# A change to a kernel

A Trainium2 kernel in raw Bass. Each change is traced through the code before it is run; then its result is given, and at the end why.

## The inputs

From the reference program:

~~~python
kernel_name = 'mk_xattn_ffn_d1_seqx_r4_6e8ebe'
~~~

The reference program's inputs, by name, type and shape:

~~~text
x: float32 [32, 128, 256]
ctx_1024: float32 [32, 128, 256]
L0_xattn_Wq: float32 [256, 256]
L0_xattn_Wk: float32 [256, 256]
L0_xattn_Wv: float32 [256, 256]
L0_xattn_Wo: float32 [256, 256]
L0_ffn_gate_w: float32 [256, 8]
L0_ffn_w1: float32 [8, 256, 1024]
L0_ffn_w2: float32 [8, 1024, 256]
~~~

## The kernel

This version passes the check below. Parts that the changes do not touch are left out, as marked.

~~~python
import math
from contextlib import ExitStack
import concourse.bass as bass
import numpy as np
from concourse import mybir
F32, F16 = mybir.dt.float32, mybir.dt.float16
I32, U32 = mybir.dt.int32, mybir.dt.uint32
ACT, ALU, AX = mybir.ActivationFunctionType, mybir.AluOpType, mybir.AxisListType
def key_block_counts(batch_blocks):
    seq, block = 512, 64
    nb = seq // block
    total = nb * nb
# ... lines 13 to 35 left out
def build(nc, x, ctxt, wq, wk, wv, wo, gate_w, w1, w2, out):
    B, S, E = x.shape
    P = 128
# ... lines 39 to 41 left out
    H = E // D
    HH = H // 2
    BLK = 64
    NX = gate_w.shape[1]
    F = w1.shape[2]
    FC = F // P
    T = B * S
    G4 = 4
# ... lines 50 to 53 left out
    LCOL = NX * TCOL
    EPS = 1e-5
    VW = D + 1
    counts = key_block_counts(S // BLK)
    PIECE = F
# ... lines 59 to 66 left out
    with ctx:
# ... lines 68 to 71 left out
        WS = sb("expert_weights", [P, (NPIECE + 1) * 2 * PIECE], F16)
        WSF = WS[:, :].bitcast(F32)
# ... lines 74 to 77 left out
        def carve(n, dt):
            size = n * (4 if dt in (F32, I32, U32) else 2)
            a = region_at[0]
            region_at[0] += size // 4
            assert region_at[0] <= 8192
            v = R[:, a:region_at[0]]
            return v if dt == F32 else v.bitcast(dt)
# ... lines 85 to 113 left out
        mv = sb("bn_mv", [P, 2, G4, 2], F32)
        sd = sb("std", [P, 2, G4], F32)
        rstd = sb("rstd", [P, 2, G4], F32)
# ... lines 117 to 128 left out
        def sems(*names):
            tag = next(phases)
            return [ctx.enter_context(nc.semaphore(f"{tag}_{n}")) for n in names]
# ... lines 132 to 147 left out
        (weights_in, gate_in, ctx_in, x_in, absmax_done, gmax_done, chain, scales_done, ident_set, ident_done,
         weights_T, weights_hi, weights_split, consts_done, gate_hi) = sems(
            "weights_in", "gate_in", "ctx_in", "x_in", "absmax_done", "gmax_done", "chain", "scales_done",
            "ident_set", "ident_done", "weights_T", "weights_hi", "weights_split", "consts_done", "gate_hi")
        with nc.Block() as block:
            @block.sync
            def _(sp):
                for n, w in enumerate((wq, wk, wv, wo)):
                    sp.dma_start(wst[:, n], w.rearrange("(c p) n -> p c n", p=P)).then_inc(weights_in, 16)
                sp.dma_start(gst, gate_w.rearrange("(c p) n -> p c n", p=P)).then_inc(gate_in, 16)
                for q in range(4):
                    b0, b1 = q * B // 4, (q + 1) * B // 4
                    sp.dma_start(ctx_all[:, b0 * E:b1 * E].rearrange("p (b e) -> p b e", e=E), ctxt[b0:b1].rearrange("b s e -> s b e")).then_inc(ctx_in, 16)
                for q in range(4):
                    b0, b1 = q * B // 4, (q + 1) * B // 4
                    sp.dma_start(xres[:, b0:b1], x[b0:b1].rearrange("b s e -> s b e")).then_inc(x_in, 16)
                sp.wait_ge(x_in, 64)
# ... lines 165 to 180 left out
            def _(dve):
# ... lines 182 to 186 left out
                nc.vector.tensor_reduce(absmax[:, 0:4], wst.rearrange("p w c n -> p w (c n)"), AX.X, ALU.max,
                                        apply_absolute_value=True).then_inc(absmax_done, 1)
                dve.wait_ge(gate_in, 16)
                nc.vector.tensor_reduce(absmax[:, WG:WG + 1], gst, AX.XY, ALU.max,
                                        apply_absolute_value=True).then_inc(absmax_done, 1)
                dve.wait_ge(ctx_in, 64)
                nc.vector.tensor_reduce(absmax[:, CTX:CTX + 1], ctx_all, AX.X, ALU.max,
                                        apply_absolute_value=True).then_inc(absmax_done, 1)
# ... lines 195 to 203 left out
                nc.vector.tensor_scalar(gT[:, 0], gst, sc[:, WG:WG + 1], None, ALU.mult).then_inc(gate_hi, 1)
                dve.wait_ge(gate_hi, 1)
                nc.vector.scalar_tensor_tensor(gT[:, 1], gst, sc[:, WG:WG + 1], gT[:, 0], ALU.mult, ALU.subtract)\
                    .then_inc(weights_split, 1)
                for n in range(4):
                    dve.wait_ge(weights_hi, n + 1)
                    nc.vector.scalar_tensor_tensor(
                        WT[:, 1, n].rearrange("p c n -> p (c n)"), psb[n][:, :], sc[:, n:n + 1],
                        WT[:, 0, n].rearrange("p c n -> p (c n)"), ALU.mult, ALU.subtract).then_inc(weights_split, 1)
# ... lines 213 to 224 left out
            def _(act):
                act.wait_ge(scales_done, 1)
                for n in range(4):
                    act.wait_ge(weights_T, n + 1)
                    nc.scalar.activation(WT[:, 0, n].rearrange("p c n -> p (c n)"), psb[n][:, :], ACT.Copy,
                                         scale=sc[:, n:n + 1]).then_inc(weights_hi, 1)
        region_at[0] = aux_at[0] = 0
        xh = [carve(G4 * E, F32).rearrange("p (b e) -> p b e", b=G4) for _ in range(2)]
        cst = carve(G4 * E, F32).rearrange("p (b e) -> p b e", b=G4)
# ... lines 234 to 241 stand in the diff
         c_copied, w_ld0, w_ld1, amx_done, w_absmax, w_gmax, wchain) = sems(
            "mv_done", "sd_done", "rstd_done", "xh_done", "x_T", "c_T", "x_hi", "x_split",
            "c_hi", "c_split", "q_mm", "k_mm", "v_mm", "q_hi", "k_hi", "v_hi", "q_split", "k_split", "v_split",
            "st_q", "st_k", "st_v", "ones_set", "bn_done", "c_copied", "w_ld0", "w_ld1", "amx_done",
            "w_absmax", "w_gmax", "wchain")
        w_ld = [w_ld0, w_ld1]
        class Group:
            def __init__(self, i, o):
                self.i, self.o = i, o
                self.g = i * 2 + o
                self.par = o % 2
                self.turn = i + o // 2
            def next(self, d):
                return Group(self.i, self.o + d)
            def exists(self):
                return not isinstance(self.g, int) or 0 <= self.g < NG
            def row(self, b):
                if isinstance(self.g, int):
                    return xres[:, self.g * G4 + b, :]
                return xres[:, bass.ds(self.g * G4 + b, 1), :].rearrange("p a e -> p (a e)")
        def groups(eng, body, drain=0):
# ... lines 263 to 269 left out
        with nc.Block() as block:
            @block.sync
            def _(sp):
                def weight(w, m, gr):
                    sp.dma_start(
                        WSF[:, bass.ds((m * NX + gr.g) * CH + PIECE, CH)].rearrange("p (c n) -> p c n", n=w.shape[2]),
                        w[bass.ds(gr.g, 1)].rearrange("a (c p) n -> p (a c) n", p=P)).then_inc(w_ld[gr.par], 16)
                def body(gr):
                    nx, g = gr.next(1), gr.g
                    if nx.exists():
                        weight(w1, 0, nx)
                    if gr.exists():
                        for w, ready, st_sem in ((0, q_split, st_q), (1, k_split, st_k)):
                            sp.wait_ge(ready, g + 1)
                            for s in range(2):
                                for c in range(EC):
                                    sp.dma_start(qkd[bass.ds(g, 1), s ^ w, :, c, w]
                                                 .rearrange("a d h m -> (a h) d m"), qk[:, w, s, c]).then_inc(st_sem, 16)
                    if nx.exists():
                        sp.wait_ge(c_T, nx.g + 1)
                        weight(w2, 1, nx)
                    if gr.exists():
                        sp.wait_ge(v_split, g + 1)
                        sp.dma_start(vd[bass.ds(g * G4, G4)].rearrange("b p n -> p b n"),
                                     vS.rearrange("p b s h v -> p b (s h v)")).then_inc(st_v, 16)
                groups(sp, body)
                sp.wait_ge(st_q, 16 * 4 * NG)
                sp.wait_ge(st_k, 16 * 4 * NG)
                sp.wait_ge(st_v, 16 * NG)
            @block.vector
            def _(dve):
                nc.vector.memset(vS[:, :, 0, :, D:VW], 1.0)
                nc.vector.memset(vS[:, :, 1, :, D:VW], 0.0).then_inc(ones_set, 1)
                def body(gr):
                    nx, g = gr.next(1), gr.g
                    if nx.exists():
                        for b in range(G4):
                            last = nc.vector.bn_stats(st[:, nx.par, b, :], nx.row(b))
# ... lines 308 to 310 left out
                        for b in range(G4):
                            last = nc.vector.bn_aggr(mv[:, nx.par, b, :], st[:, nx.par, b, :])
                        last.then_inc(mv_done, 1)
                        dve.wait_ge(sd_done, nx.g + 1)
                        nc.vector.reciprocal(rstd[:, nx.par, :], sd[:, nx.par, :]).then_inc(rstd_done, 1)
# ... lines 316 to 318 left out
                        for b in range(G4):
                            last = nc.vector.tensor_scalar(xh[nx.par][:, b, :], nx.row(b), mv[:, nx.par, b, 0:1],
                                                           rstd[:, nx.par, b:b + 1], ALU.subtract, ALU.mult)
                        last.then_inc(xh_done, 1)
                    if gr.exists():
                        for w, (hi, split, k) in enumerate(((q_hi, q_split, 2.0 ** -21), (k_hi, k_split, 2.0 ** -25))):
                            dve.wait_ge(hi, g + 1)
                            for c in range(EC):
                                last = nc.vector.scalar_tensor_tensor(qk[:, w, 1, c], psb[4 + 2 * w + c][:, :], k,
                                                                      qk[:, w, 0, c], ALU.mult, ALU.subtract)
                            last.then_inc(split, 1)
                    if nx.exists():
                        dve.wait_ge(x_hi, nx.g + 1)
                        for c in range(EC):
                            last = nc.vector.tensor_tensor(inT[:, nx.par, 0, 1, c], psb[c][:, :],
                                                           inT[:, nx.par, 0, 0, c], ALU.subtract)
                        last.then_inc(x_split, 1)
                        dve.wait_ge(c_hi, nx.g + 1)
                        for c in range(EC):
                            last = nc.vector.scalar_tensor_tensor(inT[:, nx.par, 1, 1, c], psb[2 + c][:, :],
                                                                  sc[:, CTX:CTX + 1], inT[:, nx.par, 1, 0, c],
# ... lines 340 to 350 stand in the diff
                                vS[:, b, 1, :, 0:D],
# ... lines 352 to 357 stand in the diff
                    .then_inc(w_absmax, 1)
                dve.wait_ge(w_gmax, 1)
                link = pow2_scales(dve, W1, W2 + 1, wchain, None)
                link(nc.vector.tensor_scalar(s_pre[:, :], pw[:, W1:W1 + 1], 2.0 ** -25, None, ALU.mult))
                link(nc.vector.tensor_scalar(s_hid[:, :], sc[:, W1:W1 + 1], 2.0 ** -8, None, ALU.mult))
                link(nc.vector.tensor_tensor(s_out[:, :], pw[:, W1:W1 + 1], pw[:, W2:W2 + 1], ALU.mult))
                link(nc.vector.tensor_scalar(s_out[:, :], s_out[:, :], 2.0 ** -20, None, ALU.mult))
# ... lines 365 to 368 left out
            def _(pool):
                def body(gr):
                    nx = gr.next(1)
                    if nx.exists():
                        if nx.o >= 1:
                            pool.wait_ge(c_T, nx.g)
                        nc.gpsimd.tensor_copy(cst.rearrange("p b e -> p (b e)"),
                                              ctx_all[:, bass.ds(nx.g * (G4 * E), G4 * E)]).then_inc(c_copied, 1)
                groups(pool, body)
                pool.wait_ge(w_absmax, 1)
                nc.gpsimd.partition_all_reduce(gmax[:, W1:W2 + 1], absmax[:, W1:W2 + 1], P, bass.bass_isa.ReduceOp.max)\
                    .then_inc(w_gmax, 1)
            @block.scalar
            def _(act):
                def body(gr):
                    nx, g = gr.next(1), gr.g
                    if nx.exists():
                        act.wait_ge(mv_done, nx.g + 1)
                        nc.scalar.activation(sd[:, nx.par, :], mv[:, nx.par, :, 1], ACT.Sqrt, bias=eps1[:, :],
                                             scale=2.0 ** -22).then_inc(sd_done, 1)
# ... lines 389 to 397 left out
                    if nx.exists():
# ... lines 399 to 407 left out
                        for c in range(EC):
                            last = nc.scalar.activation(inT[:, nx.par, 1, 0, c], psb[2 + c][:, :], ACT.Copy,
                                                        scale=sc[:, CTX:CTX + 1])
# ... lines 411 to 425 left out
            def _(pe):
# ... lines 427 to 433 left out
                def body(gr):
                    nx, g = gr.next(1), gr.g
                    if gr.exists():
                        pe.wait_ge(x_split, g + 1)
                        if gr.o >= 1:
                            pe.wait_ge(v_split, g)
                        project(4, WQ, inT[:, gr.par, 0]).then_inc(q_mm, 1)
                        pe.wait_ge(c_split, g + 1)
                        if gr.o >= 1:
                            pe.wait_ge(k_split, g)
                        project(6, WK, inT[:, gr.par, 1]).then_inc(k_mm, 1)
                    if nx.exists():
                        pe.wait_ge(xh_done, nx.g + 1)
                        for c in range(EC):
                            for b in range(G4):
                                last = nc.tensor.transpose(psb[c][:, b * P:(b + 1) * P],
                                                           xh[nx.par][:, b, c * P:(c + 1) * P], identf[:, :])
                        last.then_inc(x_T, 1)
                        pe.wait_ge(c_copied, nx.g + 1)
                        for c in range(EC):
                            for b in range(G4):
                                last = nc.tensor.transpose(psb[2 + c][:, b * P:(b + 1) * P],
                                                           cst[:, b, c * P:(c + 1) * P], identf[:, :])
                        last.then_inc(c_T, 1)
                    if gr.exists():
                        pe.wait_ge(q_split, g + 1)
                        for b in range(G4):
                            terms = [(a, s, c) for a, s in ((0, 0), (0, 1), (1, 0)) for c in range(EC)]
                            for n, (a, s, c) in enumerate(terms):
                                last = nc.tensor.matmul(psb[4 + b // 2][:, (b % 2) * E:(b % 2 + 1) * E],
                                                        inT[:, gr.par, 1, s, c, b * P:(b + 1) * P], WT[:, a, WV, c, :],
                                                        start=(n == 0), stop=(n == len(terms) - 1))
                        last.then_inc(v_mm, 1)
# ... lines 467 to 470 left out
        QK = [carve(2 * HH * P, F16).rearrange("p (w h n) -> p w h n", w=2, h=HH) for _ in range(4)]
        prob = [carve(UW, F32) for _ in range(2)]
        ph = carve(2 * 2 * UW, F16).rearrange("p (u s n) -> p u s n", u=2, s=2)
        VA = [beside(2 * 2 * H * VW, F16).rearrange("p (s k n) -> p s k n", s=2, k=2) for _ in range(2)]
# ... lines 475 to 483 left out
        (ld_s0, ld_s1, ld_s2, ld_s3, ld_v0, ld_v1, zeroed, sel_set, sel_done, scores, max_done, negm_done, m_T, m_copied, scoresT,
         exp_done, p_hi, p_split, pv_done, normed, o_T, o_hi, o_split, o_proj, x1_done, dchain, weighed,
         wp_hi, wp_split) = sems(
# ... lines 487 to 505 left out
            def exists(self):
                return not isinstance(self.u, int) or 0 <= self.u < NU
# ... lines 508 to 515 left out
        def batches(eng, body):
            for j in range(2):
                body(j, 0, j, True)
            with eng.Fori(1, B // 2) as i:
                for j in range(2):
                    body(i * 2 + j, i, j, False)
        with nc.Block() as block:
            @block.sync
            def _(sp):
                sp.wait_ge(zeroed, 6)
                def stacks(un):
                    g, t = un.i + un.o // TU, (un.o // 2 % G4) * S
                    src = qkd[bass.ds(g, 1), :, :, un.h, :, :, t:t + S]
                    for w in range(2):
                        sp.dma_start(QK[un.r][0:D, w], src[:, w, :, w].rearrange("a d h n -> (a d) h n"))\
                            .then_inc(ld_s[un.r], 16)
                    sp.dma_start(QK[un.r][D:3 * D].rearrange("p w h n -> p (w h) n"),
                                 src.rearrange("a s d w h n -> (a s d) (w h) n")).then_inc(ld_s[un.r], 16)
                def values(un):
                    for kb in range(2):
                        sp.dma_start(VA[un.j][kb * BLK:(kb + 1) * BLK, :, kb],
                                     vd[bass.ds(un.b, 1), kb * BLK:(kb + 1) * BLK, :]
                                     .rearrange("a p (s n) -> (a p) s n", s=2)).then_inc(ld_v[un.j], 16)
                def body(un):
                    nxt = un.next(3)
                    if nxt.exists():
                        if un.o >= 1:
                            sp.wait_ge(scoresT, un.u * 2)
                        stacks(nxt)
                    if un.h == 0 and un.exists():
                        if un.o >= 4:
                            sp.wait_ge(pv_done, un.b * 2 - 2)
                        values(un)
                for o in range(2):
                    stacks(Unit(0, o))
# ... lines 551 to 557 stand in the diff
                pool.wait_ge(sel_set, 2)
                for s in range(2):
                    for kb in range(2):
# ... lines 561 to 567 left out
                def body(un):
                    pr, done = un.next(-1), un.next(-3)
                    if done.exists():
                        pool.wait_ge(weighed, done.u + 1)
                        if done.o >= 4:
                            pool.wait_ge(o_T, done.b - 1)
                        t = otmp.rearrange("p (h k d) -> p h k d", h=HH, k=2)
                        o = ob[:, done.j, done.h * HH * D:(done.h + 1) * HH * D].rearrange("p (h d) -> p h d", d=D)
                        nc.gpsimd.tensor_tensor(o, t[:, :, 0, :], t[:, :, 1, :], ALU.add).then_inc(normed, 1)
                    if pr.exists():
                        pool.wait_ge(p_hi, pr.u + 1)
                        nc.gpsimd.tensor_tensor(ph[:, pr.h, 1], prob[pr.h], ph[:, pr.h, 0], ALU.subtract)\
                            .then_inc(p_split, 1)
# ... lines 581 to 586 stand in the diff
                    r = rec[:, h, :].rearrange("p (h k) -> p h k", k=2)
                    t = otmp.rearrange("p (h k d) -> p h k d", h=HH, k=2)
                    if step == 0:
                        dve.wait_ge(pv_done, u + 1)
                        nc.vector.reciprocal(r, po[:, :, :, D]).then_inc(dchain, 1)
                    elif step == 1:
                        dve.wait_ge(dchain, u * 2 + 1)
                        nc.vector.tensor_tensor(r, r, wcoef[:, :].unsqueeze(1).broadcast_to([P, HH, 2]), ALU.mult)\
                            .then_inc(dchain, 1)
                    else:
# ... lines 597 to 599 left out
                        nc.vector.tensor_tensor(t, po[:, :, :, 0:D], r.unsqueeze(3).broadcast_to([P, HH, 2, D]),
                                                ALU.mult).then_inc(weighed, 1)
                def weights_lo(un):
                    dve.wait_ge(wp_hi, un.u + 1)
                    nc.vector.scalar_tensor_tensor(
                        WS[:, bass.ds(un.b * (2 * PIECE) + (PIECE + un.h * HPC), HPC)],
                        WSF[:, bass.ds(un.b * PIECE + (PIECE + un.h * HPC), HPC)], wsc[:, bass.ds(un.b, 1)],
                        WS[:, bass.ds(un.b * (2 * PIECE) + un.h * HPC, HPC)], ALU.mult, ALU.subtract)\
                        .then_inc(wp_split, 1)
                def maximum(un, n):
                    dve.wait_ge(scores, un.u * 2 + (n + 1))
                    nc.vector.tensor_reduce(mxu[:, un.h, n * HH:(n + 1) * HH],
                                            psb[S0 + n][:, :].rearrange("p (g k) -> p g k", k=BLK), AX.X, ALU.max)\
                        .then_inc(max_done, 1)
                def body(un):
                    nx, done = un.next(1), un.next(-3)
# ... lines 616 to 651 left out
                    if un.h == 0 and ob_of.exists():
                        dve.wait_ge(o_hi, ob_of.b + 1)
                        nc.vector.tensor_tensor(oT[:, 1].rearrange("p c n -> p (c n)"), psb[OT][:, 0:E],
                                                oT[:, 0].rearrange("p c n -> p (c n)"), ALU.subtract).then_inc(o_split, 1)
                units(dve, body)
            @block.scalar
            def _(act):
                act.wait_ge(sel_done, 1)
                def exps(un, n):
# ... lines 661 to 664 left out
                    nc.scalar.activation(prob[h][:, n * 512:(n + 1) * 512], psb[ST0 + n][:, :], ACT.Exp,
                                         bias=pbias[:, :], scale=s_attn[:, :]).then_inc(exp_done, 1)
                def body(un):
                    pr = un.next(-1)
                    if pr.exists():
                        exps(pr, 0)
                    if un.exists():
                        u, h = un.u, un.h
                        act.wait_ge(m_T, u + 1)
                        if un.o >= 2:
                            act.wait_ge(scoresT, u * 2 - 2)
                        nc.scalar.activation(mT[0:4 * HH, h, :], psb[MI][0:4 * HH, 0:P // 2].bitcast(F16),
                                             ACT.Copy).then_inc(m_copied, 1)
                    if pr.exists():
                        exps(pr, 1)
                        act.wait_ge(exp_done, pr.u * 2 + 2)
                        if pr.o >= 2:
                            act.wait_ge(pv_done, pr.u - 1)
                        nc.scalar.activation(ph[:, pr.h, 0], prob[pr.h], ACT.Copy).then_inc(p_hi, 1)
                    if un.exists():
                        if un.o >= 2:
                            act.wait_ge(wp_split, un.b * 2 - 1)
                        nc.scalar.activation(WS[:, bass.ds(un.b * (2 * PIECE) + un.h * HPC, HPC)],
                                             WSF[:, bass.ds(un.b * PIECE + (PIECE + un.h * HPC), HPC)], ACT.Copy,
                                             scale=wsc[:, bass.ds(un.b, 1)]).then_inc(wp_hi, 1)
                units(act, body)
            @block.tensor
            def _(pe):
                pe.wait_ge(sel_done, 1)
                def body(un):
                    nx, done = un.next(1), un.next(-2)
                    if nx.exists():
                        pe.wait_ge(ld_s[nx.r], nx.turn * 48 + 48)
# ... lines 698 to 725 left out
                    if done.exists():
                        if done.h == 0:
                            pe.wait_ge(ld_v[done.j], done.turn * 32 + 32)
                        if done.o >= 2:
                            pe.wait_ge(weighed, done.u - 1)
                        pe.wait_ge(p_split, done.u + 1)
# ... lines 732 to 759 left out
        xn = [carve(G4 * E, F32).rearrange("p (b e) -> p b e", b=G4) for _ in range(2)]
        xrow = [carve(G4 * 2 * E, F16).rearrange("p (b s e) -> p b s e", b=G4, s=2) for _ in range(2)]
        xT2 = carve(G4 * 2 * E, F16).rearrange("p (b s c n) -> p b s c n", b=G4, s=2, c=EC)
# ... lines 763 to 765 left out
        (bn2, mv2, sd2, rstd2, xn_done, xr_hi, xr_split, xr_T, xr_cp, lg_mm, lg_cp, mx_done, ix_done, top_done,
         st0, st1) = sems("bn2", "mv2", "sd2", "rstd2", "xn_done", "xr_hi", "xr_split", "xr_T", "xr_cp", "lg_mm",
                          "lg_cp", "mx_done", "ix_done", "top_done", "st0", "st1")
        st_ = [st0, st1]
        with nc.Block() as block:
            @block.vector
            def _(dve):
                def body(gr):
                    nx, done = gr.next(1), gr.next(-1)
                    if nx.exists():
                        for b in range(G4):
                            last = nc.vector.bn_stats(st[:, nx.par, b, :], nx.row(b))
                        last.then_inc(bn2, 1)
                        dve.wait_ge(bn2, nx.g + 1)
                        dve.sem_inc(passed_dve, 1)
# ... lines 781 to 786 stand in the diff
                        nc.vector.tensor_copy(lg[:, j].rearrange("p b n -> p (b n)"), psb[4][:, 0:G4 * NX])\
                            .then_inc(lg_cp, 1)
                        dve.wait_ge(lg_cp, g + 1)
                        dve.sem_inc(passed_dve, 1)
                        for b in range(G4):
                            last = nc.vector.max(mx8[:, j, b, :], lg[:, j, b, :])
                        last.then_inc(mx_done, 1)
                        dve.wait_ge(mx_done, g + 1)
                        dve.sem_inc(passed_dve, 1)
# ... lines 796 to 812 stand in the diff
                        nc.vector.tensor_copy(IX[:, bass.ds(g * G4, G4), :], ix8[:, j, :, 0:2]).then_inc(top_done, 1)
                groups(dve, body, drain=1)
            @block.gpsimd
            def _(pool):
                def body(gr):
                    nx = gr.next(1)
                    if nx.exists():
                        pool.wait_ge(xr_hi, nx.g + 1)
                        nc.gpsimd.tensor_tensor(xrow[nx.par][:, :, 1, :], xn[nx.par], xrow[nx.par][:, :, 0, :],
                                                ALU.subtract).then_inc(xr_split, 1)
                groups(pool, body)
            @block.scalar
            def _(act):
                def body(gr):
                    nx, g = gr.next(1), gr.g
                    if nx.exists():
                        act.wait_ge(mv2, nx.g + 1)
                        nc.scalar.activation(sd[:, nx.par, :], mv[:, nx.par, :, 1], ACT.Sqrt, bias=eps1[:, :],
                                             scale=2.0 ** -22).then_inc(sd2, 1)
                        act.wait_ge(xn_done, nx.g + 1)
                        if nx.o >= 2:
                            act.wait_ge(lg_mm, nx.g - 1)
                            act.wait_ge(st_[nx.par], nx.turn * 16)
                        nc.scalar.activation(xrow[nx.par][:, :, 0, :], xn[nx.par], ACT.Copy).then_inc(xr_hi, 1)
                    if gr.exists():
                        act.wait_ge(xr_T, g + 1)
                        if gr.o >= 1:
                            act.wait_ge(lg_mm, g)
                        for n in range(2):
                            last = nc.scalar.activation(xT2[:, 2 * n:2 * n + 2].rearrange("p b s c n -> p (b s c n)"),
                                                        psb[n][:, :].bitcast(F16), ACT.Copy)
                        last.then_inc(xr_cp, 1)
                groups(act, body)
            @block.tensor
            def _(pe):
                def body(gr):
                    if not gr.exists():
                        return
                    g, j = gr.g, gr.par
                    pe.wait_ge(xr_split, g + 1)
                    if gr.o >= 1:
                        pe.wait_ge(xr_cp, g)
                    for b in range(G4):
                        bank = psb[b // 2][:, :].bitcast(F16).rearrange("p (b s c n) -> p b s c n", b=2, s=2, c=EC)
                        for s in range(2):
                            for c in range(EC):
                                last = nc.tensor.transpose(bank[:, b % 2, s, c, :], xrow[j][:, b, s, c * P:(c + 1) * P],
                                                           identh[:, :])
                    last.then_inc(xr_T, 1)
                    pe.wait_ge(xr_cp, g + 1)
                    if gr.o >= 1:
                        pe.wait_ge(lg_cp, g)
                    for b in range(G4):
                        terms = [(a, s, c) for a, s in ((0, 0), (0, 1), (1, 0)) for c in range(EC)]
                        for n, (a, s, c) in enumerate(terms):
                            last = nc.tensor.matmul(psb[4][:, b * NX:(b + 1) * NX], xT2[:, b, s, c, :], gT[:, a, c, :],
                                                    start=(n == 0), stop=(n == len(terms) - 1))
                    last.then_inc(lg_mm, 1)
                groups(pe, body)
            @block.sync
            def _(sp):
                def body(gr):
                    if gr.exists():
                        sp.wait_ge(xr_split, gr.g + 1)
                        sp.dma_start(xs[bass.ds(gr.g * (G4 * S), G4 * S), :].rearrange("(b p) n -> p b n", p=P),
                                     xrow[gr.par].rearrange("p b s e -> p b (s e)")).then_inc(st_[gr.par], 16)
                groups(sp, body)
                for j in range(2):
                    sp.wait_ge(st_[j], 16 * NG // 2)
        region_at[0] = 0
        upper = carve(P, F16)
        ones = carve(P, F16)
        zeros = carve(P, F16)
        iot = carve(LCOL, F16)
        iob = carve(B, F32)
# ... lines 888 to 893 stand in the diff
        cex = carve(B * NX, F16)
        rsel = carve(2 * B * NX, F32).rearrange("p (k b n) -> p k b n", k=2, b=B)
        rk = carve(2 * B, F32)
# ... lines 897 to 906 left out
        iotile = carve(NT, F32)
        cmp_ = carve(NT * NX, F32).rearrange("p (t n) -> p t n", n=NX)
        cmp2 = carve(NT * NX, F32).rearrange("p (t n) -> p t n", n=NX)
# ... lines 910 to 918 stand in the diff
                nc.gpsimd.iota(iota_i[:, :], [[1, LCOL]], base=0, channel_multiplier=0).then_inc(io_set, 1)
                pool.wait_ge(io_set, 1)
                nc.gpsimd.tensor_copy(iot, iota_i[:, :]).then_inc(io_set, 1)
                nc.gpsimd.tensor_copy(iotile, iota_i[:, 0:NT]).then_inc(io_set, 1)
                pool.wait_ge(io_set, 3)
                nc.gpsimd.iota(iota_i[:, 0:B], [[256, B]], base=0, channel_multiplier=0).then_inc(io_set, 1)
                nc.gpsimd.iota(iota_i[:, B:B + 2], [[1, 2]], base=1, channel_multiplier=2).then_inc(io_set, 1)
                pool.wait_ge(io_set, 5)
                nc.gpsimd.tensor_copy(iob, iota_i[:, 0:B]).then_inc(io_set, 1)
                nc.gpsimd.tensor_copy(pval, iota_i[:, B:B + 2]).then_inc(io_set, 1)
                nc.gpsimd.memset(ones, 1.0).then_inc(io_set, 1)
                nc.gpsimd.memset(zeros, 0.0).then_inc(io_set, 1)
                nc.gpsimd.memset(upper, 1.0).then_inc(io_set, 1)
                pool.wait_ge(io_set, 10)
                nc.gpsimd.affine_select(out=upper, in_=upper, compare_op=ALU.is_ge, fill=0.0, base=-1,
                                        pattern=[[1, P]], channel_multiplier=-1).then_inc(io_done, 1)
            @block.vector
            def _(dve):
                n = [0]
                def link(ins):
                    n[0] += 1
                    ins.then_inc(rchain, 1)
                    dve.wait_ge(rchain, n[0])
                link(nc.vector.tensor_tensor(ew[:, 0, :], MX[:, :, 1], MX[:, :, 0], ALU.subtract))
                dve.wait_ge(io_done, 1)
                for k in range(2):
                    link(nc.vector.tensor_tensor(oh[:, k], iota8.unsqueeze(1).broadcast_to([P, B, NX]),
                                                 IX[:, :, k].unsqueeze(2).broadcast_to([P, B, NX]), ALU.is_equal))
# ... lines 947 to 953 left out
                nc.vector.tensor_tensor(cex, cum, Mh, ALU.subtract).then_inc(c_mm, 1)
                dve.wait_ge(exped, 1)
                link(nc.vector.tensor_scalar(ew[:, 0, :], ew[:, 1, :], 1.0, None, ALU.add))
                link(nc.vector.reciprocal(ew[:, 0, :], ew[:, 0, :]))
                link(nc.vector.tensor_scalar(coef[:, :, 0], ew[:, 0, :], s_out[:, :], None, ALU.mult))
                link(nc.vector.tensor_tensor(coef[:, :, 1], coef[:, :, 0], ew[:, 1, :], ALU.mult))
                dve.wait_ge(rank_mm, 1)
                for k in range(2):
                    link(nc.vector.tensor_tensor(rsel[:, k].rearrange("p b n -> p (b n)"), psb[0][:, 0:B * NX], ohf[k], ALU.mult))
                    link(nc.vector.tensor_reduce(rk[:, k * B:(k + 1) * B], rsel[:, k], AX.X, ALU.add))
# ... lines 964 to 968 left out
                for k in range(2):
                    link(nc.vector.scalar_tensor_tensor(cc[:, k], IX[:, :, k], float(TCOL), cc[:, k], ALU.mult, ALU.add))
                def body(b, i, j, first):
                    if not first:
                        dve.wait_ge(list_mm, b - 1)
                    for k in range(2):
# ... lines 975 to 982 stand in the diff
                link(nc.vector.tensor_scalar(ntf, psb[1][:, 0:NX], float(SLOTS - 1), None, ALU.add))
                link(nc.vector.tensor_copy(nti, ntf))
                link(nc.vector.tensor_scalar(nti, nti, int(math.log2(SLOTS)), None, ALU.logical_shift_right))
# ... lines 986 to 989 left out
                link(nc.vector.tensor_tensor(cmp2, cmp_, ntf.unsqueeze(1).broadcast_to([P, NT, NX]), ALU.mult))
                link(nc.vector.tensor_reduce(et, cmp_, AX.X, ALU.add))
                link(nc.vector.tensor_reduce(jt, cmp2, AX.X, ALU.add))
                link(nc.vector.tensor_tensor(jt, iotile, jt, ALU.subtract))
                link(nc.vector.tensor_scalar(jt, jt, float(SLOTS // P), None, ALU.mult))
                link(nc.vector.scalar_tensor_tensor(jt, et, float(TCOL), jt, ALU.mult, ALU.add))
# ... lines 996 to 999 left out
                dve.wait_ge(list_mm, B + 1)
                link(nc.vector.tensor_scalar(val, psb[2][:, 0:LCOL], -1.0, None, ALU.add))
                link(nc.vector.tensor_scalar(isneg, val, 0.0, float(4 * T), ALU.is_lt, ALU.mult))
# ... lines 1003 to 1005 left out
                nc.vector.memset(listT[:, LCOL:LCOL + 2, 0], 0)
                link(nc.vector.memset(listT[:, LCOL:LCOL + 2, 1], 4 * T))
            @block.scalar
# ... lines 1009 to 1014 stand in the diff
                nc.tensor.matmul(psb[0][:, 0:B * NX], upper, Mh, start=True, stop=False)
                nc.tensor.matmul(psb[0][:, 0:B * NX], ones, cex, start=False, stop=True)
                nc.tensor.matmul(psb[1][:, 0:NX], ones, cex[:, (B - 1) * NX:B * NX], start=True, stop=False)
# ... lines 1018 to 1023 stand in the diff
                            last = nc.tensor.matmul(psb[2][:, 0:LCOL], lsR[:, 2 * j + k, a], lsT[:, 2 * j + k],
                                                    start=(first and j == 0 and k == 0 and a == 0), stop=False)
                    last.then_inc(list_mm, 1)
                batches(pe, body)
                nc.tensor.matmul(psb[2][:, 0:LCOL], zeros, lsT[:, 0], start=False, stop=True).then_inc(list_mm, 1)
        region_at[0] = 0
        hid = carve(2 * 2 * FC * SLOTS, F16).rearrange("p (u s f n) -> p u s f n", u=2, s=2, f=FC)
        gel = carve(2 * 512, F32).rearrange("p (u n) -> p u n", u=2)
        xT = carve(2 * 4 * SLOTS, F16).rearrange("p (u a n) -> p u a n", u=2, a=4)
        SH = SLOTS // P
        aux_at[0] = 0
        xg = [beside(SH * 2 * E, F16).rearrange("p (h n) -> p h n", h=SH) for _ in range(3)]
        ysb = [beside(SH * E, F32).rearrange("p (h n) -> p h n", h=SH) for _ in range(3)]
        (g_idx, g0, g1, g2, t_T, t_cp, h_mm, gel_done, h_hi, h_split, y_mm, y_cp, sc0, sc1, sc2) = sems(
# ... lines 1038 to 1040 left out
        W2_AT = NX * EC * 2 * PIECE
        FH = PIECE // E
# ... lines 1043 to 1046 left out
        class Tile:
            def __init__(self, i, o):
                self.i, self.o = i, o
                self.t = i * TP + o
                self.par, self.buf = o % 2, o % 3
# ... lines 1052 to 1062 left out
        with nc.Block() as block:
# ... lines 1064 to 1090 left out
                def body(tile):
                    fetch(tile)
                    if at_least(tile, 2):
                        scatter(tile.next(-2))
# ... lines 1095 to 1140 left out
                def body(tile):
                    rows_T(tile)
                    if at_least(tile, 1):
                        before = tile.next(-1)
                        output(before, expert(before))
                    hidden(tile, expert(tile))
# ... lines 1147 to 1150 left out
                def body(tile):
                    act.wait_ge(t_T, tile.t + 1)
                    if at_least(tile, 2):
                        act.wait_ge(h_mm, tile.t * NQ - NQ)
                    nc.scalar.activation(xT[:, tile.par].rearrange("p a n -> p (a n)"), psb[6][:, :].bitcast(F16), ACT.Copy)\
                        .then_inc(t_cp, 1)
                    for q in range(NQ):
                        act.wait_ge(h_mm, tile.t * NQ + (q + 1))
                        if at_least(tile, 1) or q >= 2:
                            act.wait_ge(h_split, tile.t * NQ + (q - 1))
                        nc.scalar.activation(gel[:, q % 2], psb[q][:, :], ACT.Gelu, bias=zero1[:, :], scale=s_pre[:, :])\
                            .then_inc(gel_done, 1)
                tiles(act, body)
            @block.vector
            def _(dve):
# ... lines 1166 to 1171 left out
                def body(tile):
                    if at_least(tile, 1):
                        y_copy(tile.next(-1))
                    for q in range(NQ):
                        dve.wait_ge(gel_done, tile.t * NQ + (q + 1))
                        hi = hid[:, tile.par, 0, 2 * q:2 * q + 2, :].rearrange("p f n -> p (f n)")
                        lo = hid[:, tile.par, 1, 2 * q:2 * q + 2, :].rearrange("p f n -> p (f n)")
                        nc.vector.tensor_scalar(hi, gel[:, q % 2], s_hid[:, :], None, ALU.mult).then_inc(h_hi, 1)
                        dve.wait_ge(h_hi, tile.t * NQ + (q + 1))
                        nc.vector.scalar_tensor_tensor(lo, gel[:, q % 2], s_hid[:, :], hi, ALU.mult, ALU.subtract)\
                            .then_inc(h_split, 1)
# ... lines 1183 to 1188 left out
        ysems = sems(*[f"y_ld{n}" for n in range(NC8)])
        c_one, c_done, out_st = sems("c_one", "c_done", "out_st")
        with nc.Block() as block:
            @block.sync
            def _(sp):
# ... lines 1194 to 1197 left out
                for n in range(NC8):
                    sp.wait_ge(c_done, BB * (n + 1))
                    sp.dma_start(out[n * BB:(n + 1) * BB].rearrange("b s e -> s b e"), obuf[:, n * BB:(n + 1) * BB])\
                        .then_inc(out_st, 16)
                sp.wait_ge(out_st, 16 * NC8)
# ... lines 1203 to 1231 left out
~~~

## The check

Each version is built for the chip and then run in the instruction-level simulator with its race detector on. The run must end, and the outputs must be finite and agree with the reference within bounds. A version can fail by a data race, a semaphore race, a deadlock, NaN or inf, wrong values, a read of memory that it has not written, or a refusal by the build. The simulator fills memory that was never written with NaN and refuses most reads of bytes that still belong to an earlier tile. The race detector takes semaphore waits and drains, with what follows from them, as order. Queue order serves between TensorE's matmuls and transposes, except in the row-tile case below; on another engine it does not order a compute instruction's write after an earlier compute instruction's read, whatever the distance. It also counts as data races, when nothing orders them, two engines on one PSUM bank and 32-partition quadrant, reads included; two matmuls from different row tiles of one tiling mode into one bank and quadrant; and two Pool instructions in which different Q7 cores both read or both write the same 16 partitions, the cores being counted from each operand's start partition. A wait on an engine's compute instruction covers its earlier compute instructions. Most reads of SBUF or PSUM bytes last written under another tensor's name are refused, padding included.

## Change 1, to the kernel above

~~~diff
--- before.py
+++ after.py
@@ -234,8 +234,8 @@
         inT = carve(2 * 2 * 2 * EC * 512, F16).rearrange("p (u w s c n) -> p u w s c n", u=2, w=2, s=2, c=EC)
         qk = beside(2 * 2 * EC * 512, F16).rearrange("p (w s c n) -> p w s c n", w=2, s=2, c=EC)
         vS = beside(G4 * 2 * H * VW, F16).rearrange("p (b s h v) -> p b s h v", b=G4, s=2, h=H)
+        CH = 2 * PIECE
         amx = carve(2 * NX, F32)
-        CH = 2 * PIECE
         assert 2 * NX == 2 * NG and G4 * E == PIECE
         (mv_done, sd_done, rstd_done, xh_done, x_T, c_T, x_hi, x_split, c_hi, c_split,
          q_mm, k_mm, v_mm, q_hi, k_hi, v_hi, q_split, k_split, v_split, st_q, st_k, st_v, ones_set, bn_done,
@@ -340,11 +340,6 @@
                                                                   ALU.mult, ALU.subtract)
                         last.then_inc(c_split, 1)
                     if gr.exists():
-                        dve.wait_ge(w_ld[gr.par], gr.turn * 32 + 32)
-                        nc.vector.tensor_reduce(
-                            amx.rearrange("p (m n) -> p m n", m=2)[:, :, bass.ds(g, 1)],
-                            WSF[:, PIECE:].rearrange("p (m c) -> p m c", m=2)[:, :, bass.ds(g * CH, CH)],
-                            AX.X, ALU.max, apply_absolute_value=True).then_inc(amx_done, 1)
                         dve.wait_ge(v_hi, g + 1)
                         for b in range(G4):
                             last = nc.vector.scalar_tensor_tensor(
@@ -352,6 +347,11 @@
                                 psb[4 + b // 2][:, (b % 2) * E:(b % 2 + 1) * E].rearrange("p (h d) -> p h d", h=H),
                                 2.0 ** -23, vS[:, b, 0, :, 0:D], ALU.mult, ALU.subtract)
                         last.then_inc(v_split, 1)
+                        dve.wait_ge(w_ld[gr.par], gr.turn * 32 + 32)
+                        nc.vector.tensor_reduce(
+                            amx.rearrange("p (m n) -> p m n", m=2)[:, :, bass.ds(g, 1)],
+                            WSF[:, PIECE:].rearrange("p (m c) -> p m c", m=2)[:, :, bass.ds(g * CH, CH)],
+                            AX.X, ALU.max, apply_absolute_value=True).then_inc(amx_done, 1)
                 groups(dve, body)
                 dve.wait_ge(amx_done, NG)
                 nc.vector.tensor_reduce(absmax[:, W1:W2 + 1], amx.rearrange("p (m n) -> p m n", m=2), AX.X, ALU.max)\
@@ -551,7 +551,7 @@
                 units(sp, body)
             @block.gpsimd
             def _(pool):
-                for m in QK + VA:
+                for m in VA:
                     nc.gpsimd.memset(m, 0.0).then_inc(zeroed, 1)
                 nc.gpsimd.memset(mT, 0.0).then_inc(sel_set, 1)
                 nc.gpsimd.memset(sel, 0.0).then_inc(sel_set, 1)
@@ -581,6 +581,8 @@
                 units(pool, body)
             @block.vector
             def _(dve):
+                for m in QK:
+                    nc.vector.memset(m, 0.0).then_inc(zeroed, 1)
                 def norm(un, step):
                     u, h = un.u, un.h
                     po = psb[PO + h][:, 0:HH * 2 * VW].rearrange("p (h k v) -> p h k v", h=HH, k=2)
@@ -781,6 +783,16 @@
                         for b in range(G4):
                             last = nc.vector.bn_aggr(mv[:, nx.par, b, :], st[:, nx.par, b, :])
                         last.then_inc(mv2, 1)
+                    if nx.exists():
+                        dve.wait_ge(sd2, nx.g + 1)
+                        nc.vector.reciprocal(rstd[:, nx.par, :], sd[:, nx.par, :]).then_inc(rstd2, 1)
+                        dve.wait_ge(rstd2, nx.g + 1)
+                        if nx.o >= 2:
+                            dve.wait_ge(xr_split, nx.g - 1)
+                        for b in range(G4):
+                            last = nc.vector.tensor_scalar(xn[nx.par][:, b, :], nx.row(b), mv[:, nx.par, b, 0:1],
+                                                           rstd[:, nx.par, b:b + 1], ALU.subtract, ALU.mult)
+                        last.then_inc(xn_done, 1)
                     if done.exists():
                         j, g = done.par, done.g
                         dve.wait_ge(lg_mm, g + 1)
@@ -796,17 +808,6 @@
                         for b in range(G4):
                             last = nc.vector.max_index(ix8[:, j, b, :], mx8[:, j, b, :], lg[:, j, b, :])
                         last.then_inc(ix_done, 1)
-                    if nx.exists():
-                        dve.wait_ge(sd2, nx.g + 1)
-                        nc.vector.reciprocal(rstd[:, nx.par, :], sd[:, nx.par, :]).then_inc(rstd2, 1)
-                        dve.wait_ge(rstd2, nx.g + 1)
-                        if nx.o >= 2:
-                            dve.wait_ge(xr_split, nx.g - 1)
-                        for b in range(G4):
-                            last = nc.vector.tensor_scalar(xn[nx.par][:, b, :], nx.row(b), mv[:, nx.par, b, 0:1],
-                                                           rstd[:, nx.par, b:b + 1], ALU.subtract, ALU.mult)
-                        last.then_inc(xn_done, 1)
-                    if done.exists():
                         dve.wait_ge(ix_done, g + 1)
                         dve.sem_inc(passed_dve, 1)
                         nc.vector.tensor_copy(MX[:, bass.ds(g * G4, G4), :], mx8[:, j, :, 0:2])
@@ -888,6 +889,7 @@
         pval = carve(2, F32)
         lsT = carve(4 * LCOL, F16).rearrange("p (s n) -> p s n", s=4)
         lsR = carve(4 * 2 * P, F16).rearrange("p (s a n) -> p s a n", s=4, a=2)
+        rowhot = carve(4 * P, F16).rearrange("p (s n) -> p s n", s=4)
         oh = carve(2 * B * NX, F32).rearrange("p (k b n) -> p k b n", k=2, b=B)
         Mh = carve(B * NX, F16)
         cum = carve(B * NX, F32)
@@ -910,9 +912,9 @@
         et = carve(NT, F32)
         jt = carve(NT, F32)
         iota8 = iot[:, 0:NX]
-        (io_set, io_done, tri_set, tri_done, rchain, c_mm, rank_mm, list_set, list_mm, exped, pchain, zd) = sems(
+        (io_set, io_done, tri_set, tri_done, rchain, c_mm, rank_mm, list_set, list_mm, exped, row_set, row_scaled) = sems(
             "io_set", "io_done", "tri_set", "tri_done", "rchain", "c_mm", "rank_mm", "list_set", "list_mm",
-            "exped", "pchain", "zd")
+            "exped", "row_set", "row_scaled")
         with nc.Block() as block:
             @block.gpsimd
             def _(pool):
@@ -975,8 +977,8 @@
                         s = 2 * j + k
                         r = rr[:, k, bass.ds(b, 1)]
                         c = cc[:, k, bass.ds(b, 1)]
-                        nc.vector.tensor_scalar(lsR[:, s, 0], iot[:, 0:P], r, pval[:, k:k + 1], ALU.is_equal, ALU.mult)
-                        nc.vector.tensor_scalar(lsR[:, s, 1], iot[:, 0:P], r, iob[:, bass.ds(b, 1)], ALU.is_equal, ALU.mult)
+                        last = nc.vector.tensor_scalar(rowhot[:, s], iot[:, 0:P], r, None, ALU.is_equal)
+                        last.then_inc(row_set, 1)
                         last = nc.vector.tensor_scalar(lsT[:, s], iot, c, None, ALU.is_equal)
                     last.then_inc(list_set, 1)
                 batches(dve, body)
@@ -1009,6 +1011,16 @@
             def _(act):
                 act.wait_ge(rchain, 1)
                 nc.scalar.activation(ew[:, 1, :], ew[:, 0, :], ACT.Exp, bias=zero1[:, :], scale=s_gate[:, :]).then_inc(exped, 1)
+                def body(b, i, j, first):
+                    for k in range(2):
+                        s = 2 * j + k
+                        act.wait_ge(row_set, b * 2 + (k + 1))
+                        if not first and k == 0:
+                            act.wait_ge(list_mm, b - 1)
+                        nc.scalar.activation(lsR[:, s, 0], rowhot[:, s], ACT.Copy, scale=pval[:, k:k + 1])
+                        last = nc.scalar.activation(lsR[:, s, 1], rowhot[:, s], ACT.Copy, scale=iob[:, bass.ds(b, 1)])
+                    last.then_inc(row_scaled, 1)
+                batches(act, body)
             @block.tensor
             def _(pe):
                 pe.wait_ge(c_mm, 1)
@@ -1018,6 +1030,7 @@
                 nc.tensor.matmul(psb[1][:, 0:NX], ones, Mh[:, (B - 1) * NX:B * NX], start=False, stop=True)\
                     .then_inc(rank_mm, 1)
                 def body(b, i, j, first):
+                    pe.wait_ge(row_scaled, b + 1)
                     pe.wait_ge(list_set, b + 1)
                     for k in range(2):
                         for a in range(2):
~~~

### Trace

**Step 1. The hunks.**
- Hunk 1: `CH = 2 * PIECE` now precedes `amx = carve(2 * NX, F32)`. This is a Python constant only.
- Hunk 2: in the DVE body of the second `nc.Block()`, the wait on `w_ld[gr.par]` and the reduce into `amx` move from before the `v_hi` wait to after `last.then_inc(v_split, 1)`.
- Hunks 3 and 4: the four `QK` memsets move from Pool to DVE, and `VA` stays on Pool. Semaphore `zeroed`.
- Hunks 5 and 6: in the router phase, the `rstd`/`xn` work moves ahead of the logits work. Semaphores `sd2`, `rstd2`, `xr_split`, `xn_done`.
- Hunks 7 to 11: new buffer `rowhot` and semaphores `row_set` and `row_scaled`; `pchain` and `zd` go. DVE writes the one-hot, ACT scales it into `lsR`, and PE waits for `row_scaled`.

**Step 2. Hunk 1.** `CH` is read only in later closures and `amx` does not use it. The carve order is unchanged, so nothing moves.

**Step 3. Hunk 2, the data.** The reduce reads `WSF[:, PIECE:]` columns of group g, which two DMAs write: `weight(w1, 0, nx)` and `weight(w2, 1, nx)`, each with `.then_inc(w_ld[gr.par], 16)`. The wait asks for `gr.turn * 32 + 32`. With the reduce placed later, the later `amx_done` wait for NG still covers it. The bytes of different groups are disjoint, since columns start at `(m * NX + gr.g) * CH + PIECE`.

**Step 4. Hunk 2, the semaphore.** There are two semaphores for all groups, picked by parity, so groups 0, 2, 4 share `w_ld0`. Question: can an increment for group 2 arrive before DVE has passed its wait for group 0?

SP, by hand:
- Trip -1: w1(0) adds 16 to `w_ld0`; after `c_T` 1, w2(0) adds 16.
- Trip 0: w1(1) goes to `w_ld1`; then come the waits on `q_split` 1, `k_split` 1 and `c_T` 2; w2(1) goes to `w_ld1`; then `sp.wait_ge(v_split, g + 1)` with value 1, and the `vd` store.
- Trip 1: its first act is w1(2), which adds to `w_ld0`.

DVE trip 0, before the change: wait `w_ld0` >= 32, reduce, wait `v_hi` 1, then increment `v_split` to 1. SP's w1(2) came after `v_split` 1, hence after DVE had passed the wait. That line was the only thing holding the next increment back.

DVE trip 0, after the change: wait `v_hi` 1, `v_split` reaches 1, and only then wait `w_ld0` >= 32. Once `v_split` is 1, SP is free to issue w1(2) while DVE has not yet passed its wait.

**Step 5. Does anything else order w1(2) against that wait?** Each SP wait before w1(2) is met without it. `q_split` 1 and `k_split` 1 come from DVE instructions earlier in trip 0. `c_T` 2 comes from PE, whose conditions `xh_done` 2 and `c_copied` 2 are also met earlier in DVE trip 0 or on Pool. `v_split` 1 now precedes the `w_ld0` wait.

Does anything other than the `w_ld` wait show that w2(0) has landed? No printed SP line waits on `w_ld`, and the DMAs are only issued in order. The Trainium skill's DMA page says completion is not FIFO per issuing engine, and that two DMAs in flight on one semaphore can let a wait pass before the earlier one has fully landed.

So `w_ld0` can read 32 from w1(0) plus w1(2), or from partial counts of w2(0) and w1(2), with w2(0) still in flight. The wait for 32 can be met by different increments. If so, the reduce would also read bytes that w2(0) is still writing.

**Step 6. A middle trip and the last.** For g=2, turn is 1 and the wait is 64. w1(4) is issued at the top of SP trip 3, after `v_split` 3, which DVE again raises before its wait for 64. The pattern holds at every g with g+2 < NG. At the last two groups no later load shares the semaphore, so those are clean. Lines 263 to 269, the body of `groups`, are left out; the printed waits are explicit per trip, and the printed calls on `sp` and `dve` carry no argument that asks for a join. The finding stands: an unordered increment against a wait.

**Step 7. Hunks 3 and 4.** `sp.wait_ge(zeroed, 6)` now counts 2 from Pool and 4 from DVE. Only the full total is awaited, so which engine comes first is immaterial. The loads into `QK` come from SP after that wait, and PE reads after `ld_s`. An fp16 memset in SBUF is legal on DVE.

**Step 8. Hunks 5 and 6.** Deadlock is the first question. DVE trip g waits `sd2` for group g+1, which ACT gives in its trip g after finishing trip g-1. That needs `xr_T` for group g-1 and `lg_mm` for g-2, and the latter needs `lg_cp` for g-3, done in DVE trip g-2. No cycle.

Reuse is next. `rstd` and `mv` of group nx-2 are covered because ACT passes `xn_done` for the prior group before the later `sd2` that DVE awaits. `xn` is covered by `xr_split`, whose Pool instruction waited on ACT's `xr_hi`. `mx8` two groups back is covered by a later `lg_cp` wait on DVE's own instruction. `j` and `g` are still defined under `if done.exists()`.

**Step 9. Hunks 7 to 11.** Who protects `rowhot[:, s]` from being overwritten while ACT reads? DVE in batch b waits `list_mm` b-1, so PE finished batch b-2, and PE had waited `row_scaled` b-1, so ACT had finished reading. ACT's write of `lsR` waits `list_mm` b-1 itself. `row_set` rises by two per batch and ACT asks b*2+1, then b*2+2. Pool writes `pval` and `iob`; DVE waits `io_done` before any `row_set`, so ACT's read follows. A per-partition scale on an ACT Copy is legal. The carve grows by 1 KiB, and the total cannot be formed from the printed lines.

**Step 10. Weighing.** Only the moved `w_ld` wait fails, and it lies in the earliest changed phase. Its direct form is a wait that different increments can meet; the data race of the reduce with w2 follows from it and ranks second. The forecast is a semaphore race on `w_ld0`/`w_ld1`.

Verdict before the run: it fails with a semaphore race (chance of passing: 5 in 100).

### Result

The version failed with a semaphore race.

~~~text
SemaphoreRace: SP (I-189) increments semaphore 142:B_w_ld0 from 32 to 48 and is not ordered after DVE (I-463)'s wait for it >= 32, which can be met by SP (I-171) (incremented it to 16), SP (I-173) (incremented it to 32) and also by SP (I-173) (incremented it to 32) and this update: on hardware the wait may pass after either.
~~~

## Trying a fix

Steps 4 and 5 found this fault: I-463 is the wait for 32 on `w_ld0`, I-171 and I-173 are w1(0) and w2(0), and I-189 is w1(2). SP must be held until that wait has passed; an `amx_done` wait supplies this and leaves `v_split` early.

~~~diff
--- before.py
+++ after.py
@@ -278,4 +278,6 @@
                     nx, g = gr.next(1), gr.g
                     if nx.exists():
+                        if nx.o >= 2:
+                            sp.wait_ge(amx_done, nx.g - 1)
                         weight(w1, 0, nx)
                     if gr.exists():
~~~

Group `nx.g` shares its semaphore with group `nx.g - 2`, whose reduce raises `amx_done` to `nx.g - 1`, so both parities are closed. No cycle arises: the reduce needs loads that SP issued two trips earlier. The `nx.o >= 2` guard follows other `groups` bodies, though the loop itself is left out. A fault in the later phases, such as the `rowhot` handoff, may have been hidden; that is the main risk. Chance of passing: 84 in 100.

The patched version passed the check.

The run confirms that the added `amx_done` wait closes the pair on `w_ld0` and `w_ld1`; the patched version was not run on a chip. The patch cures the fault and keeps the reduce behind `v_split`. As in the passing kernel, `weight(w1, 0, nx)` again follows the reduce of group `nx.g - 2`. Moving only the `w_ld` wait before the `v_split` increment would also serve (not run). Holding SP until that wait has passed is not the only remedy: it would also be safe for SP to issue `weight(w1, 0, nx)` only after the two loads of group `nx.g - 2` have raised the semaphore in full (not run). The guard's fit rests on left-out loop lines.

## Why change 1 failed

The rule is in the message: a wait must not be one that can also be met by an uncounted update, ordered neither after the wait nor after the increments that the wait counts. In the passing kernel the `w_ld` wait and its reduce stood before `last.then_inc(v_split, 1)`, so `sp.wait_ge(v_split, g + 1)` held SP's next load back.

A chip could be harmed: the reduce could read bytes that w1(0) or w2(0) is still loading (not run). The second set in the message, I-173 with I-189, leaves out w1(0).

The trace in hindsight. Steps 4 and 5 decided it, and they hold. Step 6 leaned on the left-out body of `groups` and said so; the result settles that nothing there orders this pair. The second fault that step 10 named, the reduce racing with w2(0), goes with the same repair, since the wait then counts only group 0's own loads. The patched version also closes the doubts on the `zeroed`, router and `rowhot` hunks as far as the simulator goes.

To carry over. When a wait, or the signal that releases the next increment of its semaphore, is moved, check that this increment is still ordered after the wait, or after the increments that the wait counts.
